# A change to a kernel

A Trainium2 kernel in raw Bass. Each change is traced through the code before it is run; then its result is given, and at the end why.

## The kernel

This version passes the check below. Parts that the changes do not touch are left out, as marked.

~~~python
import concourse.bass as bass
from concourse import mybir
from contextlib import ExitStack
P = 128
CG = 4
UG = 4
UC = CG * UG
RING = 4
NSLOT = RING * UC
W = 48
# ... lines 11 to 16 stand in the diff
    fp32, bf16, i32 = mybir.dt.float32, mybir.dt.bfloat16, mybir.dt.int32
    ALU, ACT, AX = mybir.AluOpType, mybir.ActivationFunctionType, mybir.AxisListType.X
    REDUCE_MAX = bass.bass_isa.ReduceOp.max
    N, D = x.shape
    E = src.shape[0]
    R = W1.shape[0]
    RD = R * D
    NT = -(-N // P)
    last_rows = N - (NT - 1) * P
    ACC = max(NT * P, N + W)
    C = -(-E // P)
    tail_edges = E - (C - 1) * P
    NG = -(-C // CG)
    NU = -(-NG // UG)
    NI = -(-NU // RING)
    last_units = NU - (NI - 1) * RING
    last_chunks = C - (NU - 1) * UC
    CT = -(-C // P)
    MB = -(-CT // 4)
# ... lines 36 to 41 stand in the diff
    LIST_LOADS = (CT > 1) + (rest > 0) + 1 + (tail_edges < P)
    assert NT % BT == 0 and RING == XR
    assert D == P and RD == 512 and NU == NT and NT % 2 == 0 and last_units == 2 and NI > 4
    assert NG <= 512 and MB >= 4 and CT > 1 and NSLOT <= P and NG > (NU - 1) * UG + 2
    table0 = nc.dram_tensor("table0", (N, D), fp32, kind="Internal").ap()
    table1 = nc.dram_tensor("table1", (NT * P, RD), fp32, kind="Internal").ap()
    table2 = nc.dram_tensor("table2", (NT * P, 2 * D), fp32, kind="Internal").ap()
    gathered = (table0, table1.rearrange("n (r d) -> (n r) d", d=D), table2.rearrange("n (a d) -> (n a) d", d=D))
    ctx = ExitStack()
    with ctx:
        def sb(name, shape, dt=fp32):
            return ctx.enter_context(nc.sbuf_tensor(name, shape, dt))
        def sem(name):
            return ctx.enter_context(nc.semaphore(name))
        acc = sb("acc", [P, ACC])
        src_col, code_col = sb("src_col", [P, C], i32), sb("code_col", [P, C], i32)
        key_col, rel, key0 = sb("key_col", [P, C]), sb("rel", [P, C]), sb("key0", [P, C])
        type_col = sb("type_col", [P, C], bf16)
        w_col, sw_col = sb("w_col", [P, C]), sb("sw_col", [P, C])
        base_f = sb("base_f", [P, NG])
        base_i = sb("base_i", [1, NG], i32)
# ... lines 63 to 68 stand in the diff
        gwindow = win[:, 0:RD]
        lists = [win[:, a * CT * P:(a + 1) * CT * P] for a in range(4)]
        sums = sb("sums", [P, 2, UG, RW])
        x_rows = sb("x_rows", [P, XR, D])
        h_rows = sb("h_rows", [P, XR, D])
        hT = sb("hT", [P, 2, P])
        tile_T = sb("tile_T", [P, 2, P])
        st = sb("st", [P, 2, RD])
        gagg = st[:, 0, :]
        first_f = st[:, 1, 0:P]
        W1s, W2s = sb("W1s", [P, R, D]), sb("W2s", [P, R, D])
        W3s, W3T = sb("W3s", [P, D]), sb("W3T", [P, D])
        root1s, root2s = sb("root1s", [P, D]), sb("root2s", [P, D])
        b1s, b2s = sb("b1s", [P, 1]), sb("b2s", [P, 1])
        b3z, b3row = sb("b3z", [P, D]), sb("b3row", [P, D])
        ident = sb("ident", [P, P])
        zeros = sb("zeros", [P, P])
        row0 = sb("row0", [P, P])
        iota = sb("iota", [P, RD])
        eps = sb("eps", [P, 1])
        stats = sb("stats", [P, 2, BT, 6])
        mv = sb("mv", [P, 2, BT, 2])
        std, rstd, shift = (sb(n, [P, 2, BT]) for n in ("std", "rstd", "shift"))
        ext, extg = sb("ext", [P, 5]), sb("extg", [P, 5])
        extm, extb = sb("extm", [5, 1]), sb("extb", [5, P])
        wscale = sb("wscale", [P, 1])
        small = sb("small", [1, 4])
        flag = sb("flag", [1, 1], i32)
        gtmp = sb("gtmp", [P, 6])
        bank = [ctx.enter_context(nc.psum_tensor(f"bank{k}", [P, 512], fp32)) for k in range(8)]
        list_ps, first_ps, base_ps, w3_ps, ext_ps, extg_ps = bank[4:8], bank[3], bank[0], bank[5], bank[6], bank[7]
        half_ps, mix_ps, wide_ps, own0_ps, turn_ps = bank[0:4], bank[4], bank[5], bank[6], bank[7]
        own_ps = turn_ps[:, P:2 * P]
        agg_ps, fin_ps, end_ps = bank[0:4], bank[4:6], bank[7]
        HC = UC // 2
        iota_ps = bank[6][:, 0:W]
        match_ps = bank[6][:, 64:64 + HC * W].rearrange("p (c w) -> p c w", w=W)
        s_first, s_first_f, s_first_t = sem("s_first"), sem("s_first_f"), sem("s_first_t")
        s_list = [sem(f"s_list{k}") for k in range(4)]
        s_weights = sem("s_weights")
        s_const, s_const_d = sem("s_const"), sem("s_const_d")
        s_cast_a, s_cast_d = sem("s_cast_a"), sem("s_cast_d")
        s_turned = sem("s_turned")
        s_copied_d, s_copied_a = sem("s_copied_d"), sem("s_copied_a")
        s_base, s_base_c = sem("s_base"), sem("s_base_c")
        s_ext, s_ext_t, s_ext_b, s_extg = sem("s_ext"), sem("s_ext_t"), sem("s_ext_b"), sem("s_extg")
        s_flag = sem("s_flag")
        s_w3, s_w3c = sem("s_w3"), sem("s_w3c")
        s_clear = sem("s_clear")
        s_step = sem("s_step")
        s_hold = sem("s_hold")
# ... lines 120 to 125 stand in the diff
        s_hturn, s_hT, s_own0, s_own0_add = (sem(n) for n in ("s_hturn", "s_hT", "s_own0", "s_own0_add"))
        s_prep, s_fin, s_fin_a, s_fin_d = (sem(n) for n in ("s_prep", "s_fin", "s_fin_a", "s_fin_d"))
        s_own, s_own_sb, s_zero = sem("s_own"), sem("s_own_sb"), sem("s_zero")
        s_load = [sem(f"s_load{k}") for k in range(2)]
        s_hload = [sem(f"s_hload{k}") for k in range(2)]
        s_x, s_tabled = [sem(f"s_x{b}") for b in range(NB)], [sem("s_tabled_a"), sem("s_tabled_b")]
        s_stored = [sem("s_stored0"), sem("s_stored1")]
        s_gidx, s_grow = sem("s_gidx"), sem("s_grow")
        s_gs, s_gwindow, s_gagg, s_gagg_sb, s_gmix, s_gacc = (
            sem(n) for n in ("s_gs", "s_gwindow", "s_gagg", "s_gagg_sb", "s_gmix", "s_gacc"))
        def wait(eng, s, v):
            if isinstance(v, int) and v <= 0:
                return
            eng.wait_ge(s, v)
        def hold(eng, at=None):
            if not isinstance(at, int):
                eng.sem_inc(s_hold)
        def first(b, n):
            return isinstance(b, int) and b < n
        def units(unit, first_unit=0):
            for u in range(first_unit, NU):
                unit(u // RING, u % RING)
        def fours(eng, tile):
            for v in range(XR):
                tile(v, v, 0)
            with eng.Fori(1, NT // XR) as i:
                for v in range(XR):
                    tile(i * XR + v, v, i)
            for v in range(NT % XR):
                tile(NT // XR * XR + v, v, NT // XR)
        def groups_of(u):
            return range(UG) if not isinstance(u, int) else range(min(UG, NG - u * UG))
        def chunks_of(u):
            return UC if not isinstance(u, int) else min(UC, C - u * UC)
        def group_chunks(u, q):
            return CG if not isinstance(u, int) else min(CG, C - (u * UG + q) * CG)
        def columns(t, n=1):
            return acc[:, bass.ds(t * P, n * P)]
        def row_base(r, slot):
            v, k = divmod(slot, UC)
            last = v < last_units - 1 or (v == last_units - 1 and k < last_chunks)
            return 16 * r * (NI - 1 + last)
        def pairs_of(s):
            return len(range(s, NT // 2, 2))
        def stored_by(r, s, n):
            return 16 * ((0, NT // 2, NT // 2 + pairs_of(s))[r] + n)
        def loaded_by(t, n):
# ... lines 173 to 178 stand in the diff
            return half_ps[t - (NT - 2)] if isinstance(t, int) and t >= NT - 2 else wide_ps
        def block(b):
            return acc[:, b * BT * P:(b + 1) * BT * P].rearrange("p (t d) -> p t d", d=D)
        def block_parts(b):
            if b < NB - 1:
                return [(0, BT, P)]
# ... lines 185 to 192 left out
        def _(eng):
            first_edges = src[0:P * P].rearrange("(p e) -> p e", e=P)
            eng.dma_start(first_f.bitcast(i32), first_edges).then_inc(s_first, 16)
            def load_block(b):
                for lo, hi, n in block_parts(b):
                    eng.dma_start(block(b)[0:n, lo:hi, :],
                                  x[(b * BT + lo) * P:(b * BT + hi - 1) * P + n, :].rearrange("(t p) d -> p t d", p=n)
# ... lines 200 to 202 left out
            for a, arr in ((1, src), (2, dst), (0, etype), (3, weight)):
                to = lists[a] if arr is weight else lists[a].bitcast(i32)
                eng.dma_start(to[:, 0:full].rearrange("p (t e) -> p t e", e=P),
                              arr[0:full * P].rearrange("(t p e) -> p t e", p=P, e=P)).then_inc(s_list[a], 16)
                if rest:
                    eng.dma_start(to[0:rest, full:full + P],
                                  arr[full * P:(C - 1) * P].rearrange("(p e) -> p e", e=P)).then_inc(s_list[a], 16)
                eng.dma_start(to[rest:rest + 1, full:full + tail_edges],
                              arr[(C - 1) * P:E].rearrange("(p e) -> p e", p=1)).then_inc(s_list[a], 16)
                if tail_edges < P:
                    eng.dma_start(to[rest:rest + 1, full + tail_edges:full + P],
                                  arr[E - (P - tail_edges):E].rearrange("(p e) -> p e", p=1)).then_inc(s_list[a], 16)
# ... lines 215 to 218 left out
            def load_pair(to, fr, t, signal):
                s = t % XR
                if t < NT - 2:
                    eng.dma_start(to[:, s:s + 2, :], fr[t * P:(t + 2) * P, :].rearrange("(a p) d -> p a d", p=P)
                                  ).then_inc(signal[s // 2], 16)
                else:
                    for k in range(2):
                        n = tile_rows(t + k)
                        eng.dma_start(to[0:n, s + k, :], fr[(t + k) * P:(t + k) * P + n, :]).then_inc(signal[s // 2], 16)
            for t in range(0, XR, 2):
                load_pair(x_rows, x, t, s_load)
            eng.wait_ge(s_const_d, N_CONST_D)
            weights = ((W1s[:, :, :], W1.rearrange("r f o -> f r o")), (root1s[:, :], root1),
                       (b1s[:, :], b1.rearrange("(p a) -> p a", a=1)), (W3s[:, :], W3),
                       (b3z[0:1, :], b3.rearrange("(p a) -> p a", p=1)),
                       (W2s[:, :, :], W2.rearrange("r f o -> f r o")), (root2s[:, :], root2),
                       (b2s[:, :], b2.rearrange("(p a) -> p a", a=1)))
# ... lines 236 to 241 stand in the diff
                    eng.dma_start(table0[(b * BT + lo) * P:(b * BT + hi - 1) * P + n, :].rearrange("(t p) d -> p t d", p=n),
                                  block(b)[0:n, lo:hi, :]).then_inc(s_tabled[b >= ZB], 16)
            for k in range(2):
# ... lines 245 to 258 stand in the diff
                eng.dma_start(table2[t * P:(t + 2) * P, :].rearrange("(a p) d -> p a d", p=P),
                              st[:, s, :].rearrange("p (a d) -> p a d", a=2)).then_inc(s_stored[s], 16)
            def load_x2(t):
# ... lines 262 to 273 stand in the diff
                    eng.dma_start(out[t * P:(t + 2) * P, :].rearrange("(a p) d -> p a d", p=P),
                                  st[:, s, 0:2 * D].rearrange("p (a d) -> p a d", a=2)).then_inc(s_stored[s], 16)
                else:
                    for k in range(2):
                        n = tile_rows(t + k)
                        eng.wait_ge(s_fin_d, t + k + (NT + 1))
# ... lines 280 to 285 stand in the diff
        def _(eng):
            eng.memset(ident[:, :], 0.0).then_inc(s_const, 1)
            eng.wait_ge(s_const, 1)
            eng.affine_select(out=ident[:, :], in_=ident[:, :], compare_op=ALU.not_equal, fill=1.0,
                              base=0, pattern=[[-1, P]], channel_multiplier=1).then_inc(s_const, 1)
            eng.iota(iota[:, :], [[1, RD]], base=0, channel_multiplier=0,
                     allow_small_or_imprecise_dtypes=True).then_inc(s_const, 1)
            eng.iota(first_node[:, :], [[P, NU], [0, UG]], base=0, channel_multiplier=0,
                     allow_small_or_imprecise_dtypes=True).then_inc(s_const, 1)
            def gather(table, slot, signal):
                eng.indirect_dma_start(
                    out=rows[:, slot, :], out_offset=None, in_=table[:, :],
                    in_offset=bass.IndirectOffsetOnAxis(ap=idx[:, slot:slot + 1], axis=0)).then_inc(signal, 16)
            def gather_unit(table, r, i, v):
# ... lines 300 to 306 stand in the diff
            narrow = eng.value_load(flag[0:1, 0:1], min_val=0, max_val=1)
            def table_ready(r):
                if r == 0:
                    for k in range(2):
                        eng.wait_ge(s_tabled[k], TABLED[k])
                else:
                    for s in ((1, 0) if r == 1 else (0, 1)):
                        eng.wait_ge(s_stored[s], stored_by(r, s, 0))
            def fast(r):
                table_ready(r)
                units(lambda i, v: gather_unit(gathered[r], r, i, v), first_unit=0 if r else RING)
            def general(r):
                table_ready(r)
                with eng.Fori(0, C) as c:
                    eng.wait_ge(s_gidx, c + (r * C + 1))
                    hold(eng)
                    gather(gathered[r], 0, s_grow)
            with eng.If(narrow == 1):
                for r in range(3):
                    fast(r)
            with eng.Else():
                for k in range(NSLOT):
                    eng.wait_ge(s_row[k], 16)
                eng.sem_inc(s_clear)
                for r in range(3):
                    general(r)
        @program.scalar
        def _(eng):
# ... lines 335 to 337 left out
            def normalise(out_rows, in_rows, p, k):
                n = out_rows.shape[0]
                return eng.activation(out_rows, in_rows, ACT.Relu, bias=shift[0:n, p, k:k + 1], scale=rstd[0:n, p, k:k + 1])
            def table_rows(b, last):
                if b < last:
                    root_of_var(b + 1, (b + 1) % 2, BT)
                eng.wait_ge(s_shift, b + 1)
                for lo, hi, n in block_parts(b):
                    for t in range(lo, hi):
                        a = block(b)[0:n, t, :]
                        ins = normalise(a, a, b % 2, t)
                ins.then_inc(s_tab, 1)
# ... lines 350 to 355 left out
            part = lists[0][0:C - full, full:full + P]
            eng.activation(part, part.bitcast(i32), ACT.Copy).then_inc(s_cast_a, 1)
# ... lines 358 to 374 left out
            eng.wait_ge(s_flag, 1)
            narrow = eng.value_load(flag[0:1, 0:1], min_val=0, max_val=1)
            def own_turned(t, s):
                eng.wait_ge(s_hturn, t + 1)
# ... lines 379 to 387 left out
            def wide_out(t, s, n):
                eng.wait_ge(s_fin, t + 1)
                wait(eng, s_stored[s], n * 16)
                eng.activation(st[:, s, :], wide_of(t)[:, :], ACT.Copy).then_inc(s_fin_a, 1)
            def own_out(t):
                eng.wait_ge(s_own, t + 1)
# ... lines 394 to 398 left out
            def finish1(t, v, n, events):
# ... lines 400 to 402 left out
                eng.wait_ge(s_stored[v // 2], n * 16 + stored_by(1, 0, 0))
                normalise(st[:, v // 2, s * 2 * D:s * 2 * D + D], fin_of(t, s)[:, 0:D], s, 0).then_inc(s_fin_a, 1)
            def finish1_last(events):
# ... lines 406 to 409 left out
                eng.wait_ge(s_stored[h], t // XR * 16 + stored_by(1, 0, 0))
                for k in range(2):
                    normalise(st[:, h, k * 2 * D:k * 2 * D + D], fin_of(t + k, k)[:, 0:D], 0, k).then_inc(s_fin_a, 1)
            def first_round():
                def sums_out(u, v, h, w):
                    eng.wait_ge(s_half, u * 2 + (h + 1))
                    wait(eng, s_mix, u - 1)
                    eng.activation(sums[:, v % 2, 2 * h:2 * h + w, :].rearrange("p g w -> p (g w)"),
                                   half_ps[v % 2 * 2 + h][:, 0:w * RW], ACT.Copy).then_inc(s_sums, 1)
                def unit(i, v):
                    u = i * RING + v
                    for q in range(UG):
# ... lines 422 to 431 left out
                        if n:
                            eng.wait_ge(s_shift, NB + g + 1)
                            for k in range(n):
                                slot = rows[:, v * UC + q * CG + k, :]
                                ins = normalise(slot, slot, p, k)
                            ins.then_inc(s_norm, 1)
# ... lines 438 to 450 left out
                eng.wait_ge(s_own, NT - 2)
# ... lines 452 to 457 left out
            def fast(r):
                def unit(i, v):
# ... lines 460 to 462 left out
                    if not first(u, 1):
                        eng.wait_ge(s_acc, u * UG + (r * NG + UG) if not isinstance(u, int) else r * NG + min(u * UG + UG, NG))
# ... lines 465 to 469 left out
            def general(r):
                if r == 0:
                    clear_early()
                    with eng.Fori(0, C) as c:
                        with eng.Fori(0, NT) as v:
                            event = c * NT + v + 1
                            eng.wait_ge(s_gagg, event)
                            eng.activation(gagg, agg_ps[0][:, :], ACT.Copy).then_inc(s_gagg_sb, 1)
                eng.wait_ge(s_gacc, (r + 1) * C * NT)
                def tile(t, v, i):
                    s = v % 2
                    if r == 0:
                        own_turned(t, s)
                        eng.wait_ge(s_own0_add, t + 1)
                    prep(r, t, s)
                    if r == 0:
                        finish0(t, s, i * 2 + v // 2)
                    elif r == 1:
                        finish1(t, v, i, NB)
                fours(eng, tile)
# ... lines 490 to 497 left out
        def _(eng):
# ... lines 499 to 505 left out
            for n in range(4 * MB):
                a, t4 = TURNS[n // MB], n % MB
                if n == 3 * MB:
                    eng.wait_ge(s_const_d, N_CONST_D)
                    eng.wait_ge(s_copied_d, 2 * MB)
                    eng.matmul(base_ps[:, 0:NG], row0[:, :], key_col[:, 0:C:CG], start=True, stop=True).then_inc(s_base, 1)
# ... lines 512 to 515 left out
                for t in range(4 * t4, min(4 * t4 + 4, CT)):
                    k = min(P, C - t * P)
                    ins = eng.transpose(list_ps[n % 4][:, (t % 4) * P:(t % 4) * P + k], lists[a][0:k, t * P:(t + 1) * P],
                                        ident[0:k, 0:k])
                ins.then_inc(s_turned, 1)
# ... lines 521 to 527 left out
            eng.matmul(w3_ps[:, P:P + D], row0[:, :], b3z[:, :], start=True, stop=True).then_inc(s_w3, 1)
            eng.wait_ge(s_base_c, 1)
            eng.wait_ge(s_w3c, 1)
            eng.wait_ge(s_flag, 1)
            narrow = eng.value_load(flag[0:1, 0:1], min_val=0, max_val=1)
            def mix(rhs, w):
                for k in range(R):
                    ins = eng.matmul(mix_ps[:, 0:w], W1s[:, k, :], rhs(k), start=(k == 0), stop=(k == R - 1))
                return ins
            def own_turn(i, t, slot):
                eng.wait_ge(s_hload[slot // 2], loaded_by(t, i))
                wait(eng, s_own_sb, t - 2)
                eng.transpose(turn_ps[:, 0:P], h_rows[:, slot, :], ident[:, :]).then_inc(s_hturn, 1)
            def own0(t, s):
                eng.wait_ge(s_hT, t + 1)
                wait(eng, s_own0_add, t)
                eng.matmul(own0_ps[:, 0:P], root1s[:, :], hT[:, s, :], start=True, stop=True).then_inc(s_own0, 1)
            def wide_in(t, s):
                eng.wait_ge(s_prep, t + 1)
                if not isinstance(t, int) or t < NT - 2:
                    wait(eng, s_fin_a, t)
                eng.matmul(wide_of(t)[:, :], tile_T[:, s, :], W2s[:, :, :].rearrange("p r d -> p (r d)"),
# ... lines 550 to 555 stand in the diff
                wide_in(t, s)
                own_in(t, s, x_slot)
            def finish(r, t, s):
                eng.wait_ge(s_prep, t + (r * NT + 1))
                if r == 1 and first(t, 2):
                    eng.wait_ge(s_fin_a, NT)
                    eng.wait_ge(s_acc, NG)
                elif r == 1:
                    eng.wait_ge(s_fin_a, t + (NT - 1))
                elif first(t, 2):
                    eng.wait_ge(s_fin_a, 2 * NT)
                wait(eng, s_fin_d, t + ((r - 1) * NT - 1))
                if r == 1:
# ... lines 569 to 574 stand in the diff
                    wait(eng, s_acc, u * UG)
                    mix(lambda k: sums[:, v % 2, 0:w, k * W:(k + 1) * W], w * W).then_inc(s_mix, 1)
                def unit(i, v):
                    u = i * RING + v
                    for q in range(UG):
                        h = q // 2
                        if q in groups_of(u):
                            n = group_chunks(u, q)
                            g = u * UG + q
                            eng.wait_ge(s_wide, g + 1)
                            if q % 2 == 0:
                                wait(eng, s_sums, u * 2 + (h - 3))
# ... lines 587 to 596 stand in the diff
                        if q == 1:
                            own_turn(i, u, v)
                            if not first(u, 1):
                                mix_unit(u - 1, v - 1, UG)
                    own0(u, v % 2)
                    if u == NU - 1:
                        mix_unit(u, v, NG - u * UG)
                    if not first(u, 2):
                        finish0(u - 2, v % 2, (v - 2) % XR)
# ... lines 606 to 608 left out
                for t in range(NT - 2, NT):
                    own_in(t, t % 2, t % XR)
            def fast(r):
                def unit(i, v):
                    u = i * RING + v
                    eng.wait_ge(s_window, u * 2 + ((r - 1) * 2 * NU + 2))
                    if not first(u, RING) or r > 1:
                        eng.wait_ge(s_acc, u * UG + (r * NG - (RING - 1) * UG) if not first(u, RING) else r * NG)
# ... lines 617 to 625 stand in the diff
                        if q == 1 and not first(u, 2):
                            finish(r, u - 2, v % 2)
                if r == 1:
                    eng.wait_ge(s_sums, 2 * NU)
                    eng.wait_ge(s_fin_a, NT)
                units(unit)
                for t in range(NT - 2, NT):
                    finish(r, t, t % 2)
            def general(r):
                with eng.Fori(0, C) as c:
                    eng.wait_ge(s_grow, c * 16 + (r * C * 16 + 16))
                    hold(eng)
                    with eng.Fori(0, NT) as v:
                        event = c * NT + v + (r * C * NT + 1)
                        eng.wait_ge(s_gwindow, event)
                        if r == 0:
                            eng.matmul(agg_ps[0][:, :], rows[:, 0, :], gwindow, start=True, stop=True).then_inc(s_gagg, 1)
                            eng.wait_ge(s_gagg_sb, event)
                            mix(lambda k: gagg[:, k * P:(k + 1) * P], P).then_inc(s_gmix, 1)
                        else:
                            eng.matmul(mix_ps[:, 0:P], rows[:, 0, :], gwindow[:, 0:P], start=True, stop=True).then_inc(s_gmix, 1)
                def tile(t, v, i):
                    if r == 0:
                        own_turn(i, t, v)
                        own0(t, v % 2)
                        finish0(t, v % 2, v)
                    else:
                        finish(r, t, v % 2)
                eng.wait_ge(s_gacc, (r + 1) * C * NT)
                fours(eng, tile)
            with eng.If(narrow == 1):
# ... lines 657 to 659 left out
            with eng.Else():
                for r in range(3):
                    general(r)
        @program.vector
        def _(eng):
            steps = [0]
            def link(ins):
                steps[0] += 1
                ins.then_inc(s_step, 1)
                eng.wait_ge(s_step, steps[0])
            eng.wait_ge(s_first, 16)
            eng.tensor_copy(first_f, first_f.bitcast(i32)).then_inc(s_first_f, 1)
# ... lines 672 to 677 left out
            for u in range(RING):
                eng.tensor_copy(idx[:, u * UC:(u + 1) * UC], first_ps[:, u * UC:(u + 1) * UC]).then_inc(s_idx, 1)
            def mean_and_var(e, p, sources):
                hold(eng, e)
                for k, rows_k in enumerate(sources):
                    ins = eng.bn_stats(stats[0:rows_k.shape[0], p, k, :], rows_k)
                ins.then_inc(s_stats, 1)
                eng.wait_ge(s_stats, e + 1)
                hold(eng, e)
                for k, rows_k in enumerate(sources):
                    n = rows_k.shape[0]
                    ins = eng.bn_aggr(mv[0:n, p, k, :], stats[0:n, p, k, :])
                ins.then_inc(s_mv, 1)
            def scale_and_shift(e, p, n):
# ... lines 692 to 694 left out
                eng.scalar_tensor_tensor(out=shift[:, p, 0:n], in0=mv[:, p, 0:n, 0], scalar=-1.0, in1=rstd[:, p, 0:n],
                                         op0=ALU.mult, op1=ALU.mult).then_inc(s_shift, 1)
# ... lines 697 to 703 left out
            for a in (1, 2):
                eng.wait_ge(s_list[a], 16 * LIST_LOADS)
                eng.tensor_copy(lists[a][:, 0:full], lists[a][:, 0:full].bitcast(i32))
                part = lists[a][0:C - full, full:full + P]
                eng.tensor_copy(part, part.bitcast(i32)).then_inc(s_cast_d, 1)
            scale_and_shift(EARLY - 1, (EARLY - 1) % 2, BT)
            for a, to in ((1, src_col), (2, key_col)):
                for t in range(MB):
# ... lines 712 to 714 left out
                    eng.tensor_copy(to[:, t * 512:t * 512 + w], list_ps[n % 4][:, 0:w]).then_inc(s_copied_d, 1)
# ... lines 716 to 736 left out
            link(eng.tensor_scalar(ext[:, 1:4:2], ext[:, 1:4:2], -1.0, None, ALU.mult))
            eng.sem_inc(s_ext)
            link(eng.scalar_tensor_tensor(out=key0[:, :], in0=type_col[:, :], scalar=float(W), in1=rel[:, :],
                                          op0=ALU.mult, op1=ALU.add))
# ... lines 741 to 749 left out
            link(eng.tensor_tensor(wscale[:, :], extg[:, 2:3], extg[:, 3:4], ALU.add))
            link(eng.tensor_scalar(wscale[:, :], wscale[:, :], RANGE_EPS, None, ALU.add))
            link(eng.reciprocal(wscale[:, :], wscale[:, :]))
            link(eng.tensor_scalar(sw_col[:, :], w_col[:, :], extg[:, 3:4], wscale[:, 0:1], ALU.add, ALU.mult))
            link(eng.tensor_scalar(small[:, 0:1], extg[0:1, 0:1], float(W), None, ALU.is_lt))
            link(eng.tensor_scalar(small[:, 1:2], extg[0:1, 1:2], 0.0, None, ALU.is_le))
            link(eng.tensor_scalar(small[:, 3:4], extg[0:1, 4:5], float(P), None, ALU.is_le))
            link(eng.tensor_tensor(small[:, 2:3], small[:, 0:1], small[:, 1:2], ALU.mult))
            link(eng.tensor_tensor(small[:, 2:3], small[:, 2:3], small[:, 3:4], ALU.mult))
            eng.tensor_copy(flag[:, :], small[:, 2:3]).then_inc(s_flag, 1)
# ... lines 760 to 765 left out
            eng.tensor_copy(W3T[:, :], w3_ps[:, 0:P])
            eng.tensor_copy(b3row[:, :], w3_ps[:, P:P + D]).then_inc(s_w3c, 1)
            def clear_rest():
                eng.wait_ge(s_tabled[1], TABLED[1])
                eng.memset(acc[:, ZB * BT * P:ACC], 0.0).then_inc(s_zero, 1)
            eng.wait_ge(s_flag, 1)
            narrow = eng.value_load(flag[0:1, 0:1], min_val=0, max_val=1)
# ... lines 773 to 778 stand in the diff
                    skip_runtime_bounds_check_because="the lists name nodes of the graph alone")[1]
            def add(r, g, base, sums_ps):
                a = acc[:, bass.ds(base, W)]
                wait(eng, s_acc, g + r * NG)
                eng.tensor_tensor(a, a, sums_ps, ALU.add).then_inc(s_acc, 1)
            def add_own0(t):
                a = columns(t)
                eng.wait_ge(s_own0, t + 1)
                eng.tensor_tensor(a, a, own0_ps[:, 0:P], ALU.add).then_inc(s_own0_add, 1)
            def finish1(t, v, n, events):
                s = v % 2
                eng.wait_ge(s_fin, t + (NT + 1))
                mean_and_var(t + events, s, [fin_of(t, s)[:, 0:D]])
                eng.wait_ge(s_stored[v // 2], n * 16 + stored_by(1, 0, 0))
                eng.tensor_tensor(st[:, v // 2, s * 2 * D + D:s * 2 * D + 2 * D], fin_of(t, s)[:, 0:D], b3row[:, :], ALU.add).then_inc(s_fin_d, 1)
                eng.tensor_copy(columns(t), zeros[:, :]).then_inc(s_zero, 1)
                scale_and_shift(t + events, s, 1)
            def finish1_last(events):
# ... lines 797 to 799 left out
                mean_and_var(t + events, 0, [fin_of(t + k, k)[:, 0:D] for k in range(2)])
                eng.wait_ge(s_stored[h], t // XR * 16 + stored_by(1, 0, 0))
                for k in range(2):
                    eng.tensor_tensor(st[:, h, k * 2 * D + D:k * 2 * D + 2 * D], fin_of(t + k, k)[:, 0:D], b3row[:, :],
                                      ALU.add).then_inc(s_fin_d, 1)
# ... lines 805 to 807 left out
            def finish2(t, v, n):
                h, s = v // 2, v % 2
                eng.wait_ge(s_fin, t + (2 * NT + 1))
                eng.wait_ge(s_stored[h], n * 16 + stored_by(2, h, 0))
                eng.wait_ge(s_load[h], n * 16 + (x_loads(h) + 16))
                eng.tensor_tensor(st[:, h, s * D:(s + 1) * D], fin_of(t, s)[:, 0:D], x_rows[:, v, :], ALU.add).then_inc(s_fin_d, 1)
# ... lines 814 to 822 left out
            def take_idx(code, c, v, n, r=0):
                table_rows(idx[:, v * UC:v * UC + n], code[:, bass.ds(c, n)], r).then_inc(s_idx, 1)
            def first_round():
# ... lines 826 to 834 left out
                def unit(i, v):
                    u = i * RING + v
                    for q in range(UG):
# ... lines 838 to 840 left out
                        if raw:
                            for k in range(n):
                                eng.wait_ge(s_row[v * UC + q * CG + k], 16)
                            mean_and_var(NB + g, p, [rows[:, v * UC + q * CG + k, :] for k in range(n)])
                        if n:
                            if q == 0 and not first(u, 2):
                                eng.wait_ge(s_half, u * 2 - 2)
                            for k in range(n):
                                c = u * UC + (q * CG + k)
                                ins = eng.tensor_scalar(wide[:, v % 2, q * CG + k, :], iota[:, 0:RW], key0[:, bass.ds(c, 1)],
                                                        sw_col[:, bass.ds(c, 1)], ALU.is_equal, ALU.mult)
                            ins.then_inc(s_wide, 1)
                            if raw:
                                scale_and_shift(NB + g, p, n)
                        if q == 1 and not first(u, 1) and (not isinstance(u, int) or u + RING - 1 < NU):
                            eng.wait_ge(s_half, u * 2)
# ... lines 857 to 868 left out
            def fast(r):
                code, wt = (code_col, sw_col) if r < 2 else (src_col, w_col)
                def weigh(c, v, h, n, u):
                    lo, n = h * HC, min(HC, n - h * HC)
                    slots = window[:, v * UC + lo:v * UC + lo + n, :]
                    part = u * 2 + ((r - 1) * 2 * NU + h + 1)
                    wait(eng, s_window, part - 1)
# ... lines 876 to 878 left out
                    eng.wait_ge(s_eq, part)
                    eng.tensor_tensor(slots, match_ps[:, 0:n, :],
                                      wt[:, bass.ds(c + lo, n)].unsqueeze(2).to_broadcast([P, n, W]),
                                      ALU.mult).then_inc(s_window, 1)
                if r == 1:
                    eng.wait_ge(s_half, 2 * NU)
# ... lines 885 to 892 left out
                def unit(i, v):
# ... lines 894 to 900 left out
                    eng.wait_ge(s_agg, u + ((r - 1) * NU + 1))
# ... lines 902 to 918 left out
            def general(r):
# ... lines 920 to 927 left out
                with eng.Fori(0, C) as c:
                    start, at, wt, ty, ok, key = (gtmp[:, k:k + 1] for k in range(6))
                    done = c * (NT * per + pre) + (0, C * (NT * 8 + 3), C * (NT * 10 + 6))[r]
                    table_rows(idx[:, 0:1], code[:, bass.ds(c, 1)], r).then_inc(s_gidx, 1)
                    eng.memset(start, 0.0).then_inc(s_gs, 1)
                    eng.tensor_copy(wt, weights[:, bass.ds(c, 1)]).then_inc(s_gs, 1)
                    eng.tensor_scalar(ty, type_col[:, bass.ds(c, 1)], float(P), 1.0, ALU.mult, ALU.add).then_inc(s_gs, 1)
                    with eng.Fori(0, NT) as v:
                        event = c * NT + v + (r * C * NT + 1)
                        so_far = done + v * per + pre
                        eng.wait_ge(s_gs, so_far)
                        eng.tensor_tensor(at, key_col[:, bass.ds(c, 1)], start, ALU.subtract).then_inc(s_gs, 1)
                        if r == 0:
                            eng.wait_ge(s_gs, so_far + 1)
                            eng.tensor_scalar(ok, at, 0.0, None, ALU.is_ge).then_inc(s_gs, 1)
                            eng.tensor_scalar(key, at, float(P), None, ALU.is_lt).then_inc(s_gs, 1)
                            eng.wait_ge(s_gs, so_far + 3)
                            eng.tensor_tensor(ok, ok, key, ALU.mult).then_inc(s_gs, 1)
                            eng.tensor_tensor(at, at, ty, ALU.add).then_inc(s_gs, 1)
                            eng.wait_ge(s_gs, so_far + 5)
                            eng.tensor_tensor(at, at, ok, ALU.mult).then_inc(s_gs, 1)
                            eng.wait_ge(s_gs, so_far + 6)
                            eng.tensor_scalar(at, at, -1.0, None, ALU.add).then_inc(s_gs, 1)
                        eng.wait_ge(s_gs, so_far + (per - 1))
                        width = RD if r == 0 else P
                        eng.tensor_scalar(gwindow[:, 0:width], iota[:, 0:width], at, wt,
                                          ALU.is_equal, ALU.mult).then_inc(s_gwindow, 1)
                        eng.tensor_scalar(start, start, float(P), None, ALU.add).then_inc(s_gs, 1)
                        a = columns(v)
                        eng.wait_ge(s_gmix, event)
                        eng.tensor_tensor(a, a, mix_ps[:, 0:P], ALU.add).then_inc(s_gacc, 1)
# ... lines 959 to 994 left out
~~~

## The check

Each version is built for the chip and then run in the instruction-level simulator with its race detector on. The run must end, and the outputs must be finite and agree with the reference within bounds. A version can fail by a data race, a semaphore race, a deadlock, NaN or inf, wrong values, a read of memory that it has not written, or a refusal by the build. The simulator fills memory that was never written with NaN and refuses most reads of bytes that still belong to an earlier tile.

## Change 1, to the kernel above

~~~diff
--- before.py
+++ after.py
@@ -11,6 +11,7 @@
 XR = 4
 BT = 7
 EARLY = 6
+OB = 8
 LN_EPS = 1e-5
 RANGE_EPS = 1e-8
 def build(nc, x, src, dst, etype, weight, W1, root1, b1, W2, root2, b2, W3, b3, out):
@@ -36,6 +37,7 @@
     RW = R * W
     NB = NT // BT
     RAW = RING * UG
+    NO = NU // RING
     WIN = max(2 * UC * RW, 4 * CT * P)
     full = (CT - 1) * P
     rest = C - full - 1
@@ -63,6 +65,8 @@
         first_node = sb("first_node", [P, NU * UG])
         idx = sb("idx", [P, NSLOT], i32)
         rows = sb("rows", [P, NSLOT, D])
+        spare = sb("spare", [P, D])
+        single_src, single_code = sb("single_src", [NO, P], i32), sb("single_code", [NO, P], i32)
         win = sb("win", [P, WIN])
         wide = win[:, 0:2 * UC * RW].rearrange("p (a c w) -> p a c w", a=2, w=RW)
         window = win[:, 0:NSLOT * W].rearrange("p (s w) -> p s w", w=W)
@@ -120,6 +124,9 @@
         s_idx, s_eq, s_window = sem("s_idx"), sem("s_eq"), sem("s_window")
         s_row = [sem(f"s_row{k}") for k in range(NSLOT)]
         s_agg, s_acc = sem("s_agg"), sem("s_acc")
+        s_single = [[sem(f"s_single{r}{b}") for b in range(2)] for r in range(3)]
+        s_single_code = sem("s_single_code")
+        s_single_list = sem("s_single_list")
         s_stats, s_mv, s_std, s_rstd, s_shift, s_norm, s_tab = (
             sem(n) for n in ("s_stats", "s_mv", "s_std", "s_rstd", "s_shift", "s_norm", "s_tab"))
         s_wide, s_half, s_sums, s_mix = (sem(n) for n in ("s_wide", "s_half", "s_sums", "s_mix"))
@@ -173,6 +180,12 @@
             return 16 * (n + 1 + (isinstance(t, int) and t >= NT - 2))
         def x_loads(s):
             return 16 * (pairs_of(s) + ((NT // 2 - 1) % 2 == s))
+        def is_single(r, u, k=UC - 1):
+            return k == UC - 1 and u % RING == RING - 1 and (r > 0 or u >= RING)
+        def single_number(r, j):
+            return r * NO + j - 1
+        def single_buffer(n):
+            return rows[:, NSLOT - 1, :] if n % 2 == 0 else spare[:, :]
         def fin_of(t, s):
             return end_ps if isinstance(t, int) and t == NT - 1 else fin_ps[s]
         def wide_of(t):
@@ -236,6 +249,10 @@
             assert len(weights) == N_WEIGHTS
             for to, fr in weights:
                 eng.dma_start(to, fr).then_inc(s_weights, 16)
+            last = NO * RING * UC * P
+            for to, arr in ((single_src, src), (single_code, etype)):
+                eng.dma_start(to[:, :], arr[0:last].rearrange("(j c e) -> j c e", c=RING * UC, e=P)[:, RING * UC - 1, :]
+                              ).then_inc(s_single_list, 16)
             for b in range(NB):
                 eng.wait_ge(s_tab, b + 1)
                 for lo, hi, n in block_parts(b):
@@ -245,14 +262,18 @@
                 eng.wait_ge(s_tabled[k], TABLED[k])
             for t in range(0, XR, 2):
                 load_pair(h_rows, table0, t, s_hload)
-            for t in range(NT):
+            eng.wait_ge(s_flag, 1)
+            narrow = eng.value_load(flag[0:1, 0:1], min_val=0, max_val=1)
+            def table1_out(t):
                 eng.wait_ge(s_fin_a, t + 1)
                 eng.dma_start(table1[t * P:(t + 1) * P, :], st[:, t % 2, :]).then_inc(s_stored[t % 2], 16)
-                if t % 2 == 1 and t - 1 + XR < NT:
-                    eng.wait_ge(s_own, t + 1)
-                    load_pair(x_rows, x, t - 1 + XR, s_load)
-                    load_pair(h_rows, table0, t - 1 + XR, s_hload)
-            for t in range(0, NT, 2):
+            def next_h(t):
+                eng.wait_ge(s_hturn, t + 1)
+                load_pair(h_rows, table0, t - 1 + XR, s_hload)
+            def next_x(t):
+                eng.wait_ge(s_own, t + 1)
+                load_pair(x_rows, x, t - 1 + XR, s_load)
+            def table2_out(t):
                 s = t // 2 % 2
                 eng.wait_ge(s_fin_a, t + (NT + 2))
                 eng.wait_ge(s_fin_d, t + 2)
@@ -262,12 +283,15 @@
                 s = t % XR
                 eng.dma_start(x_rows[:, s:s + 2, :], table2[t * P:(t + 2) * P, D:2 * D].rearrange("(a p) d -> p a d", p=P)
                               ).then_inc(s_load[s // 2], 16)
-            for s in range(2):
-                eng.wait_ge(s_stored[s], stored_by(2, s, 0))
-            eng.wait_ge(s_own, NT)
-            for t in range(0, XR, 2):
-                load_x2(t)
-            for t in range(0, NT, 2):
+            def first_x2():
+                table_stored(2)
+                eng.wait_ge(s_own, NT)
+                for t in range(0, XR, 2):
+                    load_x2(t)
+            def table_stored(r):
+                for s in range(2):
+                    eng.wait_ge(s_stored[s], stored_by(r, s, 0))
+            def out_pair(t):
                 s = t // 2 % 2
                 if t < NT - 2:
                     eng.wait_ge(s_fin_d, t + (NT + 2))
@@ -280,6 +304,81 @@
                         eng.dma_start(out[(t + k) * P:(t + k) * P + n, :], st[0:n, s, k * D:(k + 1) * D]).then_inc(s_stored[s], 16)
                 if t + XR < NT:
                     load_x2(t + XR)
+            def single_rows(r, j, lo, hi):
+                n = single_number(r, j)
+                if lo == 0:
+                    if n == 0:
+                        eng.wait_ge(s_half, 2 * RING)
+                        eng.wait_ge(s_single_list, 32)
+                    elif n > 1:
+                        r0, j0 = divmod(n - 1, NO)
+                        u = j0 * RING + RING - 1
+                        if r0 == 0:
+                            eng.wait_ge(s_half, 2 * u + 2)
+                        else:
+                            eng.wait_ge(s_agg, (r0 - 1) * NU + u + 1)
+                    if r == 1 and j == 0:
+                        eng.wait_ge(s_single_code, 1)
+                numbers, table = (single_src, single_code, single_src)[r], (table0, gathered[1], table2)[r]
+                for p in range(lo, hi, OB):
+                    found = nc.values_load_multi_w_load_instructions(
+                        numbers[j:j + 1, p:p + OB], engines=(mybir.EngineType.SP,), min_val=0, max_val=table.shape[0] - 1,
+                        skip_runtime_bounds_check_because="the lists name nodes of the graph alone")[1]
+                    for k in range(OB):
+                        eng.dma_start(single_buffer(n)[p + k:p + k + 1, :], table[bass.ds(found[k], 1), 0:D]
+                                      ).then_inc(s_single[r][n % 2], 16)
+            def singles(r, u):
+                if u < 2:
+                    if r > 0:
+                        single_rows(r, 0, u * P // 2, (u + 1) * P // 2)
+                else:
+                    j, part = divmod(u + 2, RING)
+                    if j < NO:
+                        single_rows(r, j, part * P // RING, (part + 1) * P // RING)
+            def fast0():
+                for u in range(NU):
+                    if u % 2 == 0 and 2 <= u < NT - 2:
+                        next_h(u - 1)
+                    if u > 2:
+                        table1_out(u - 3)
+                        if u % 2 == 0 and u < NT:
+                            next_x(u - 3)
+                    singles(0, u)
+                for t in range(NT - 3, NT):
+                    table1_out(t)
+            def fast1():
+                table_stored(1)
+                for u in range(NU):
+                    if u % 2 == 0 and u > 2:
+                        table2_out(u - 4)
+                    singles(1, u)
+                for t in range(NT - 4, NT, 2):
+                    table2_out(t)
+            def fast2():
+                first_x2()
+                for u in range(NU):
+                    if u % 2 == 0 and u > 2:
+                        out_pair(u - 4)
+                    singles(2, u)
+                for t in range(NT - 4, NT, 2):
+                    out_pair(t)
+            def general():
+                for t in range(NT):
+                    table1_out(t)
+                    if t % 2 == 1 and t - 1 + XR < NT:
+                        next_x(t)
+                        next_h(t)
+                for t in range(0, NT, 2):
+                    table2_out(t)
+                first_x2()
+                for t in range(0, NT, 2):
+                    out_pair(t)
+            with eng.If(narrow == 1):
+                fast0()
+                fast1()
+                fast2()
+            with eng.Else():
+                general()
             for s in range(2):
                 eng.wait_ge(s_stored[s], stored_by(2, s, x_loads(s) // 16))
         @program.gpsimd
@@ -300,7 +399,8 @@
                 u = i * RING + v
                 eng.wait_ge(s_idx, u + (r * NU + 1))
                 for k in range(chunks_of(u)):
-                    gather(table, v * UC + k, s_row[v * UC + k])
+                    if not is_single(r, u, k):
+                        gather(table, v * UC + k, s_row[v * UC + k])
             for v in range(RING):
                 gather_unit(x, 0, 0, v)
             eng.wait_ge(s_flag, 1)
@@ -550,6 +650,8 @@
                            start=True, stop=True).then_inc(s_fin, 1)
             def own_in(t, s, x_slot):
                 wait(eng, s_own_sb, t)
+                if isinstance(t, int):
+                    eng.wait_ge(s_load[x_slot // 2], loaded_by(t, t // XR))
                 eng.matmul(own_ps, root2s[:, :], tile_T[:, s, :], start=True, stop=False)
                 eng.matmul(own_ps, x_rows[:, x_slot, :], ident[:, :], start=False, stop=True).then_inc(s_own, 1)
             def finish0(t, s, x_slot):
@@ -569,6 +671,16 @@
                     eng.transpose(fin_of(t, s)[:, 0:D], tile_T[:, s, :], ident[:, :]).then_inc(s_fin, 1)
                 else:
                     eng.matmul(fin_of(t, s)[:, 0:D], tile_T[:, s, :], W3T[:, :], start=True, stop=True).then_inc(s_fin, 1)
+            def chunk_rows(r, u, k):
+                slot = u % RING * UC + k
+                if is_single(r, u, k):
+                    n = single_number(r, u // RING)
+                    so_far = len(range(n, single_number(r, 0 if r else 1) - 1, -2))
+                    eng.wait_ge(s_single[r][n % 2], 16 * P * so_far)
+                    return single_buffer(n)
+                if r > 0 or u >= RING:
+                    eng.wait_ge(s_row[slot], u // RING * 16 + (row_base(r, slot) + 16))
+                return rows[:, slot, :]
             def first_round():
                 def mix_unit(u, v, w):
                     eng.wait_ge(s_sums, u * 2 + 2)
@@ -587,10 +699,7 @@
                             if first(u, RING):
                                 eng.wait_ge(s_norm, g + 1)
                             for k in range(n):
-                                if not first(u, RING):
-                                    slot = v * UC + q * CG + k
-                                    eng.wait_ge(s_row[slot], i * 16 + (row_base(0, slot) + 16))
-                                ins = eng.matmul(half_ps[v % 2 * 2 + h][:, q % 2 * RW:(q % 2 + 1) * RW], rows[:, v * UC + q * CG + k, :],
+                                ins = eng.matmul(half_ps[v % 2 * 2 + h][:, q % 2 * RW:(q % 2 + 1) * RW], chunk_rows(0, u, q * CG + k),
                                                  wide[:, v % 2, q * CG + k, :], start=(k == 0), stop=(k == n - 1))
                             if q % 2 == 1 or q == groups_of(u)[-1]:
                                 ins.then_inc(s_half, 1)
@@ -617,9 +726,7 @@
                     for q in groups_of(u):
                         n = group_chunks(u, q)
                         for k in range(n):
-                            slot = v * UC + q * CG + k
-                            eng.wait_ge(s_row[slot], i * 16 + (row_base(r, slot) + 16))
-                            ins = eng.matmul(agg_ps[v][:, q * W:(q + 1) * W], rows[:, slot, :], window[:, slot, :],
+                            ins = eng.matmul(agg_ps[v][:, q * W:(q + 1) * W], chunk_rows(r, u, q * CG + k), window[:, v * UC + q * CG + k, :],
                                              start=(k == 0), stop=(k == n - 1))
                         if q == groups_of(u)[-1]:
                             ins.then_inc(s_agg, 1)
@@ -773,6 +880,9 @@
             def codes():
                 link(eng.scalar_tensor_tensor(out=code_col[:, :], in0=src_col[:, :], scalar=float(R), in1=type_col[:, :],
                                               op0=ALU.mult, op1=ALU.add))
+                eng.wait_ge(s_single_list, 32)
+                eng.scalar_tensor_tensor(out=single_code[:, :], in0=single_src[:, :], scalar=float(R), in1=single_code[:, :],
+                                         op0=ALU.mult, op1=ALU.add).then_inc(s_single_code, 1)
             def bases(u, n):
                 return nc.values_load_multi_w_load_instructions(
                     base_i[0:1, bass.ds(u * UG, n)], engines=(mybir.EngineType.DVE,), min_val=0, max_val=N - 1,
~~~

### Trace

1. Hunks in order.
- `OB = 8` and `NO = NU // RING` are constants.
- `spare`, `single_src` and `single_code` are new SBUF tensors. Six `s_single[r][b]`, `s_single_code` and `s_single_list` are new semaphores.
- `is_single`, `single_number` and `single_buffer` are index helpers (`rows` slot 63 or `spare`).
- SP loads the two lists with `s_single_list`. It then waits `s_flag` and branches into `fast0/1/2` or `general`. `next_h` waits on `s_hturn`, `next_x` on `s_own`. `single_rows` issues 128 row DMAs per chunk.
- Pool skips the single chunks.
- PE `own_in` gains an `s_load` wait. `chunk_rows` chooses operand and wait in the matmuls of `first_round` and `fast`.
- DVE `codes` writes `single_code`.

2. Sizes. The asserts (NT a multiple of 7, NT%4 == 2, `MB >= 4`, `NG <= 512`) fit NT = NU = 98 with C near 1563. That gives NG = 391, CT = 13 and NO = 24, and the last unit has 3 groups. SBUF: acc 50192, seven columns of 6252 = 43764, type 3126, base_f and base_i 3128, first_node and idx 1824, rows 32768, win 26624, sums 6144, and the rest about 22.2 KB. The sum is about 189800, plus 1536 new = about 191.3 KB. That is below the roughly 208 KiB usable which the Trainium skill's SBUF page gives. Semaphores number about 148 + 8, below the 256 on the core, of which some are reserved.

3. Do the lists name the right edges? `last` = 24·64·128 = 196608, at most E. Row j is chunk 64j+63, and unit 4j+3 chunk 15 is (4j+3)·16+15 = 64j+63. Slot partition p holds edge p of its chunk, and the DMA writes `[p + k:p + k + 1]` from `found[k]`, so they match. j stops at 23 (unit 95), which has all 16 chunks.

4. Which table row? Round 0 reads `table0[src]`. Round 1 reads `gathered[1]` at src·4+type, as `code_col` does. Round 2 reads `table2[src]`, columns 0:D, the half that `finish1` on ACT writes normalised. Values stay below 2^24, exact in DVE's fp32. The new DVE operands are int32 SBUF tiles, both from partition 0, which is legal.

5. Who writes the lists before the reads? `single_rows` at n = 0 waits `s_single_list` 32, both DMAs in full. Round 1, j = 0, waits `s_single_code` 1, carried by the writing instruction. The in-place add waits for the list too. `single_src` is only read after loading. SP issues the list loads before anything that depends on `codes`, so DVE's new wait cannot form a cycle.

6. Buffer reuse. Numbers: r=0 j=1 is n=0; j=23 is 22; r=1 j=0 is 23; r=2 j=0 is 47.
- n=0 writes slot 63, last used by unit 3. `s_half` rises by 2 a unit, so `2 * RING` = 8 marks unit 3 done. The statistics and normalisation of that slot precede `s_norm`, hence precede PE.
- n=1 takes the fresh `spare`.
- n=2: divmod(1,24) = (0,1), unit 7, `s_half` 16, which is n=0's user.
- n=24: divmod(23,24) = (0,23), unit 95, 192, which is n=22's user.
- n=25: (1,0), unit 3, `s_agg` 4, which is n=23's user.
- n=49: (2,0), `s_agg` 98+4 = 102.
The argument `n - 1` accounts for the −1 and the −2 together, so each wait names the right reader.

7. Can PE read rows not landed, or can another batch meet its wait? Each single adds 128·16 = 2048. `so_far` for n=0 is len(range(0,-1,-2)) = 1. For n=23 in r=1 range(23,22,-2) gives 1, and for n=24 also 1; the last gives 12, or 24576. The full count covers every row DMA, as the Trainium skill's DMA page demands for independent engines. The next batch on that semaphore starts only after PE's unit has finished, so it cannot fill an earlier count. Each round has its own pair.

8. Pool counts. Slot 63 is served only by v=3, k=15. Its sole gather now is unit 3 of round 0, which DVE awaits at 16. The other slots keep `u // RING * 16 + row_base + 16`. `general` on Pool still finds 16 on every slot. No printed wait expects more of `s_row[63]`; some DVE lines are left out.

9. `h_rows` are refilled earlier. At SP u=2, `next_h(1)` waits `s_hturn` 2 and loads tiles 4 and 5 into slots 0 and 1. The printed reader of `h_rows` is the transpose, which carries `s_hturn`. At u=94 `next_h(93)` loads pair 96, the last one; `u < NT - 2` excludes u=96. `x_rows`: u=4..96 gives pairs 4..96, each after `s_own`.

10. With h now ahead of x, does an h wait still cover x? It would not, since DMAs on one queue are unordered. The new line `eng.wait_ge(s_load[x_slot // 2], loaded_by(t, t // XR))` closes it for integer t. At t=96 it needs 16·(24+2) = 416: 24 earlier pairs plus two separate DMAs. `units` is a Python loop, so t is always an integer on the fast path. In `general` a register t skips the wait, but there x is still issued before h, and that branch runs only when `narrow` is 0.

11. Deadlock in `fast0`. SP u=2 blocks on `s_half` 8 before `table1_out(0)`. Unit 3's aggregation needs no store; the first store wait is ACT's for t=2, fed by PE in unit 4. u=3 stores 0, and u=4 stores 1 and loads x and h pairs. At u=6, `s_hturn` 6 needs turn 5, hence own results to t=2, whose store wait was served at u=3. Single j is issued at u = 4j−2..4j+1, where SP has needed PE only through about unit 4j, ahead of unit 4j+3. At u=10 the wait for unit 7 is already met. The last stores are 95, 96 and 97.

12. `fast1` and `fast2`. `table_stored(1)` precedes reads of table1 and `table_stored(2)` those of table2. Single j=0 goes out in u=0,1 before any store. `table2_out(u - 4)` at u=8 needs finish 5, made in unit 7 at q=1, while unit 7's rows left by u=5. At u=4m the first unissued single belongs to unit 4m+3, whereas the store needs tile 4m−3. Some DVE placement is left out, but there are about six units of slack. In round 2 `out_pair(0)` at u=4 gives tile 4 both its store count and `load_x2(4)`. Tails 94 and 96 follow both loops.

13. SP operands. A register load from partition j of an int32 tile and eight values at once differ from DVE's loads from partition 0. The Trainium skill does not state a limit there. DMAs to a single partition are ordinary, and 512-byte rows give few descriptors. `chunk_rows` is evaluated while the matmul's arguments are built, so its wait is emitted before the matmul.

14. Weighing. No fault followed from the printed lines. The riskiest new access is the row DMA refilling slot 63 or `spare` under PE; `r0, j0 = divmod(n - 1, NO)` with its `s_half`/`s_agg` waits closes it. The remaining doubt is builder limits on SP's register loads and the left-out DVE lines. The forecast is that it should pass.

Verdict before the run: it passes the check (chance of passing: 77 in 100).

### Result

The version passed the check.

## Why change 1 passed

A near version failed with a data race:

~~~text
RaceCondition: Single-core race (core 0)
READ(x_rows) without proper synchronization with prior op WRITE(x_rows) that updates s_load0 to 32, but this READ only waited on s_load0 >= 16. The prior op is SDMA packets on HWDGE queue of SP (qSPDynamicHW) engines 0,1,2,3,4,5,6,7,8,9,10,11,12,13,14,15 (#129 on engine 0).
Prior Instruction I-609 :  SP DMACopy wait:S[s_own]>=2 out=[dt.float32@x_rows_set:[[512, 128], [128, 2], [1, 128]]] in=[dt.float32@in_x_dram_set+65536:[[128, 128], [16384, 2], [1, 128]]] queue=qSPDynamicHW mode=Copy oob_is_err=True cce_op=AluOpType.bypass single_packet=False ant_dge_precooked=True  update:S[s_load0]+=16
[cut]
~~~

From that version to this one:

~~~diff
--- before.py
+++ after.py
@@ -651,4 +651,6 @@
             def own_in(t, s, x_slot):
                 wait(eng, s_own_sb, t)
+                if isinstance(t, int):
+                    eng.wait_ge(s_load[x_slot // 2], loaded_by(t, t // XR))
                 eng.matmul(own_ps, root2s[:, :], tile_T[:, s, :], start=True, stop=False)
                 eng.matmul(own_ps, x_rows[:, x_slot, :], ident[:, :], start=False, stop=True).then_inc(s_own, 1)
~~~

`next_h(u - 1)` now refills `h_rows` at SP's u = 2, while `next_x(u - 3)` refills `x_rows` for the same tiles only at u = 4. Before the change `load_pair(x_rows, ...)` stood directly ahead of `load_pair(h_rows, ...)`. The Trainium skill's DMA page says that a semaphore increment lands only after every earlier write from that SDMA engine. For these full pairs, PE's wait on `s_hload` in `own_turn` therefore covered x as well. Once x is issued after h, that wait no longer covers x.

The kept line is `eng.wait_ge(s_load[x_slot // 2], loaded_by(t, t // XR))`. For t = 4 it asks `s_load0` for 16·(1 + 1) = 32.

The near version lacks it. Its message names the SP copy that waits `s_own` >= 2 and reads x at element 65536, which is row 512, tile 4: the load of `next_x(1)`. That copy raises `s_load0` to 32, but, as the message puts it, the READ "only waited on s_load0 >= 16". The message does not name the reader. It is likely the `own_in` matmul on `x_rows[:, x_slot, :]` for tile 4. The deciding rule, that a read needs the count its own write reaches or another wait that covers that write, comes from the message's "without proper synchronization".

The trace in hindsight. The forecast was right. Step 10 decided it and found the protecting line, but its reason is false: "since DMAs on one queue are unordered". The increment is strongly ordered behind earlier writes of its engine; the h count fails because x pair 4 is issued later, at u = 4 against u = 2.

Step 12 is false in "about six units of slack". Tile 4m−3 finishes in unit 4m−1, and the unissued single belongs to unit 4m+3, so the slack is four.

Steps 2, 8 and 12 lean on inferred sizes or left-out lines. NT = 98 is an inference, since the printed asserts also admit 126. The pass settles, for the checker, step 13's doubt about SP's register loads and the left-out DVE placement; a chip run was not made (not run).

To carry over. When a change splits two loads that were issued back to back and moves one ahead of the other, find each reader that waited only on the later load's semaphore. Give it a wait on its own load's semaphore, with the count recomputed for that tile.
